# Embedding and dense feature interaction tower with a three-layer MLP

A Trainium2 kernel in raw Bass, and a series of changes to it. Each change is traced through the code, then its result is given.

The kernel takes 128 samples per tile and runs the tiles through a software pipeline on five engines. GPSIMD gathers 26 embedding rows per sample into `emb`. The Tensor engine transposes, mixes, projects and forms pairwise products in PSUM banks, while the Scalar and Vector engines evacuate the banks, take norms and rescale. Weights are centred and folded once, in `prepare_*` and `fold*` calls placed ahead of the loops and inside their first two passes. Every engine runs its own program, and only counted semaphores such as `prod_done`, `gw_done` and `wlt_ready` order one engine's reads and writes against another's.

## The inputs

The reference program's inputs, by name, type and shape:

~~~text
r_dense_t: float32 [2048, 256]
ids: int32 [2048, 26]
tbl_0: float32 [12500, 64]
tbl_1: float32 [125000, 64]
tbl_2: float32 [1000, 64]
tbl_3: float32 [1250, 64]
tbl_4: float32 [1000, 64]
tbl_5: float32 [1000, 64]
tbl_6: float32 [12500, 64]
tbl_7: float32 [12500, 64]
tbl_8: float32 [12500, 64]
tbl_9: float32 [1000, 64]
tbl_10: float32 [1250, 64]
tbl_11: float32 [1000, 64]
tbl_12: float32 [1000, 64]
tbl_13: float32 [1000, 64]
tbl_14: float32 [1250, 64]
tbl_15: float32 [12500, 64]
tbl_16: float32 [1000, 64]
tbl_17: float32 [12500, 64]
tbl_18: float32 [1250, 64]
tbl_19: float32 [125000, 64]
tbl_20: float32 [125000, 64]
tbl_21: float32 [1250, 64]
tbl_22: float32 [1000, 64]
tbl_23: float32 [1000, 64]
tbl_24: float32 [1250, 64]
tbl_25: float32 [1250, 64]
W_top1: float32 [768, 512]
b_top1: float32 [512]
W_top2: float32 [512, 256]
b_top2: float32 [256]
W_top3: float32 [256, 1]
L0_rec_Wd: float32 [128, 256]
L0_rec_gd: float32 [128]
L0_rec_bd: float32 [128]
L0_rec_Ws: float32 [128, 64]
L0_rec_gs: float32 [128]
L0_rec_bs: float32 [128]
L0_rec_Wsi: float32 [32, 26]
L0_rec_gsi: float32 [32]
L0_rec_bsi: float32 [32]
L0_rec_Wl: float32 [512, 528]
L0_rec_gl: float32 [512]
L0_rec_bl: float32 [512]
~~~

## The kernel

This version passes the check below. Parts that the changes do not touch are left out, as marked.

~~~python
from contextlib import ExitStack
import concourse.bass as bass
from concourse import mybir
FP32 = mybir.dt.float32
INT32 = mybir.dt.int32
ALU = mybir.AluOpType
ACT = mybir.ActivationFunctionType
AXX = mybir.AxisListType.X
P = 128
NF, D = 26, 64
E = 128
NP = 32
DD = 256
MAXD, DIMS = 512, 384
H1, H2 = 512, 256
EPS = 1e-5
NQ = 4
NJ = P // NQ
GRAM = NP + 2
ND = NP // 2
PAIR = ND * NP
ROWS = PAIR + 2 * NP
RC = 5
ZB_PAIR = ND * NP
ZB_X = (NP + ND) * NP
BATCHES = [range(0, 4), range(4, 7), range(7, 10), range(10, 13)]
HALVES = [range(0, 14), range(14, 26)]
ACT_FEATURES = 12
ACT_PIECES = 4
GATE = (1, 3, 4, 4)
def tri(i, j):
    return i * (i - 1) // 2 + j
def after(engine, sem, value):
    if value > 0:
        engine.wait_ge(sem, value)
def window(x, first, *dims):
    return bass.AP(x[:, 0:1].tensor, first, [x[:, 0:1].ap[0]] + [list(d) for d in dims])
def tower(nc, a, out):
    T = a["ids"].shape[0] // P
    tables = [a[f"tbl_{f}"] for f in range(NF)]
    with ExitStack() as ctx:
        def sb(name, shape, dt=FP32):
            return ctx.enter_context(nc.sbuf_tensor(name, shape, dt))
        def bank(name, shape):
            return ctx.enter_context(nc.psum_tensor(name, shape, FP32))
        def sem(name):
            return ctx.enter_context(nc.semaphore(name))
        ws = sb("ws", [P, D]); wsi = sb("wsi", [NP, NF]); wd = sb("wd", [P, DD])
        gs = sb("gs", [P, 1]); bs = sb("bs", [P, 1]); gd = sb("gd", [P, 1]); bd = sb("bd", [P, 1])
        gsi = sb("gsi", [P, NP]); bsi = sb("bsi", [P, NP]); gl = sb("gl", [P, 3]); bl = sb("bl", [P, 3])
# ... lines 51 to 53 left out
        ones = sb("ones", [P, P]); eps = sb("eps", [P, 1])
        wsc = sb("wsc", [P, 2, D]); wsg = sb("wsg", [P, 2, D])
        gram_w = sb("gram_w", [P, P]); projw = sb("projw", [P, E]); mix = sb("mix", [P, NQ * NP])
        bias_y = sb("bias_y", [P, NP]); wdt = sb("wdt", [P, 2, E]); wlt = sb("wlt", [P, RC, MAXD])
        wsq = sb("wsq", [P, 4, ROWS]); wex = sb("wex", [P, 4, 2 * NP])
        twice = sb("twice", [P, 2, 2 * NP]); gain = sb("gain", [P, ROWS]); gain_t = sb("gain_t", [P, RC])
        u1 = sb("u1", [P, 4, NP + 1]); u2 = sb("u2", [P, 4, NP]); u3 = sb("u3", [P, 4, NP])
        wmean = sb("wmean", [P, RC]); b1p = sb("b1p", [P, 4])
        idx = sb("idx", [P, T, NF], INT32)
        emb = [sb(f"emb{h}", [P, NF, D]) for h in range(2)]
        nrm = sb("nrm", [P, D, NP])
        byn = [sb(f"byn{h}", [P, NJ, D]) for h in range(2)]
        embt = sb("embt", [P, 4, P]); prod = [sb(f"prod{h}", [P, 8, D]) for h in range(2)]
        var_n = sb("var_n", [P, NF]); var_m = sb("var_m", [P, NF]); std_n = sb("std_n", [P, NF]); rstd_n = sb("rstd_n", [P, NF])
        mixed = [sb(f"mixed{h}", [P, 512]) for h in range(2)]
        yb = [sb(f"yb{h}", [P, 2, 16, NP]) for h in range(2)]
        sq = sb("sq", [P, 2, 16, NP])
        var_y = [sb(f"var_y{h}", [P, 32]) for h in range(2)]
        std_y = [sb(f"std_y{h}", [P, 32]) for h in range(2)]
        rstd_y = [sb(f"rstd_y{h}", [P, 32]) for h in range(2)]
        V = [sb(f"V{h}", [P, 2, 4, 4, NQ, GRAM]) for h in range(2)]
# ... lines 75 to 86 left out
        wtmp = scratch[:, 4 * 528:4 * 528 + 2 * ND * 2 * NP].rearrange("p (o d c) -> p o d c", o=2, d=ND)
        b_a, b_mix, b_y, b_z = bank("b_a", [P, 512]), bank("b_mix", [P, 512]), bank("b_y", [P, 2, 512]), bank("b_z", [P, 512])
        b_x, b_l0, b_l1 = bank("b_x", [P, 512]), bank("b_l0", [P, 512]), bank("b_l1", [P, 512])
        b_l = [b_l0, b_l1]
        w_rec, w_x, w_mlp, w_wl = sem("w_rec"), sem("w_x"), sem("w_mlp"), sem("w_wl")
        ident_ready, center_ready, const_chain = sem("ident_ready"), sem("center_ready"), sem("const_chain")
        wsc_mm, mixw_mm, gramw_mm, projw_mm, biasy_mm, wdt_mm, b1p_mm, gain_mm, wlt_mm = (
            sem("wsc_mm"), sem("mixw_mm"), sem("gramw_mm"), sem("projw_mm"), sem("biasy_mm"), sem("wdt_mm"), sem("b1p_mm"),
            sem("gain_mm"), sem("wlt_mm"))
        wsc_ready, mixw_ready, gramw_ready, projw_ready, wdt_ready, mlp_ready, wsq_zero, wsq_act, wsq_ready, gain_ready, wlt_ready = (
            sem("wsc_ready"), sem("mixw_ready"), sem("gramw_ready"), sem("projw_ready"), sem("wdt_ready"), sem("mlp_ready"),
            sem("wsq_zero"), sem("wsq_act"), sem("wsq_ready"), sem("gain_ready"), sem("wlt_ready"))
        idx_loaded = [sem(f"idx_loaded{h}") for h in range(2)]
        gathered = [[sem(f"gathered{h}{b}") for b in range(4)] for h in range(2)]
        emb_transposed, embt_copied, gw_done = sem("emb_transposed"), sem("embt_copied"), sem("gw_done")
        prod_done, varn_done, varm_done, stdn_done, rstdn_done, nrm_ready, act_nrm, byn_ready = (
            sem("prod_done"), sem("varn_done"), sem("varm_done"), sem("stdn_done"), sem("rstdn_done"), sem("nrm_ready"), sem("act_nrm"), sem("byn_ready"))
        mix_done, mixed_copied, proj_done = sem("mix_done"), sem("mixed_copied"), sem("proj_done")
        y_biased, y_squared, vary_done, stdy_done, rstdy_done, y_scaled = (
            sem("y_biased"), sem("y_squared"), sem("vary_done"), sem("stdy_done"), sem("rstdy_done"), sem("y_scaled"))
        gram_done, zs_copied, zb_ready, zt_done, zt_copied = (
            sem("gram_done"), sem("zs_copied"), sem("zb_ready"), sem("zt_done"), sem("zt_copied"))
        dense_loaded = [sem(f"dense_loaded{h}") for h in range(2)]
        x_transposed, dt_copied, x_projected, x_step, x_std, x_rstd, xn_done, xt_done, x_copied = (
            sem("x_transposed"), sem("dt_copied"), sem("x_projected"), sem("x_step"), sem("x_std"), sem("x_rstd"), sem("xn_done"),
            sem("xt_done"), sem("x_copied"))
        o_done, o_step, o_std, o_rstd, z_ready, zz_done, zz_copied = (
            sem("o_done"), sem("o_step"), sem("o_std"), sem("o_rstd"), sem("z_ready"), sem("zz_done"), sem("zz_copied"))
        h1_done, h1_relued, h2_done, h2_relued, y_done, y_copied, out_stored = (
            sem("h1_done"), sem("h1_relued"), sem("h2_done"), sem("h2_relued"), sem("y_done"), sem("y_copied"), sem("out_stored"))
        N_REC, N_X, N_MLP, N_WL = 4, 3, 8, 3
# ... lines 118 to 120 left out
        def column(x):
            return x.rearrange("(p o) -> p o", o=1)
        def features(b):
            return range(2 * BATCHES[b][0], 2 * BATCHES[b][-1] + 2)
        def real(t):
            return 0 <= t < T
# ... lines 127 to 138 left out
            def load(dst, src, s, slow=False):
                sp.dma_start(dst, src, allow_slow_non_contiguous=slow).then_inc(s, 16)
# ... lines 141 to 169 left out
        def _(pool):
            nc.gpsimd.memset(ident[:, :], 0.0).then_inc(ident_ready, 1)
            pool.wait_ge(ident_ready, 1)
            nc.gpsimd.affine_select(out=ident[:, :], in_=ident[:, :], compare_op=ALU.not_equal, fill=1.0, base=0,
                                    pattern=[[-1, P]], channel_multiplier=1).then_inc(ident_ready, 1)
            for t in range(T):
                if t < 2:
                    pool.wait_ge(idx_loaded[t], 16)
                for b in range(4):
                    after(pool, nrm_ready, 2 * (t - 2) + b // 2 + 1)
                    if b == 0:
                        after(pool, act_nrm, ACT_PIECES * (t - 1))
                    after(pool, gram_done, 4 * (t - 2) + GATE[b])
                    for f in features(b):
                        pool.indirect_dma_start(out=emb[t % 2][:, f, :], out_offset=None, in_=tables[f],
                                                in_offset=bass.IndirectOffsetOnAxis(ap=idx[:, t, f:f + 1], axis=0)
                                                ).then_inc(gathered[t % 2][b], 16)
        @block.tensor
        def _(pe):
            def prepare():
                pe.wait_ge(w_rec, 16 * N_REC)
                pe.wait_ge(center_ready, 1)
                nc.tensor.matmul(b_a[:, 0:D], center[:, :], ws[:, :], start=True, stop=True).then_inc(wsc_mm, 1)
                nc.tensor.matmul(b_x[0:NF, 0:NP], wsi[:, :], center_p[:, :], start=True, stop=True).then_inc(mixw_mm, 1)
                pe.wait_ge(wsc_ready, 1)
                both = wsc[:, :, :].rearrange("p a d -> p (a d)")
                nc.tensor.matmul(b_y[:, 0, 0:P], both, both, start=True, stop=True).then_inc(gramw_mm, 1)
                nc.tensor.transpose(b_y[:, 1, 0:E], wsg[:, :, :].rearrange("p a d -> p (a d)"), ident[:, :]).then_inc(projw_mm, 1)
                pe.wait_ge(mixw_ready, 1)
                nc.tensor.matmul(b_z[:, 0:NP], ones[0:NF, :], mix[0:NF, 0:NP], start=True, stop=True).then_inc(biasy_mm, 1)
                pe.wait_ge(w_x, 16 * N_X)
                for c in range(2):
                    last = nc.tensor.matmul(b_mix[:, c * E:(c + 1) * E], wd[:, c * P:(c + 1) * P], center[:, :], start=True, stop=True)
                last.then_inc(wdt_mm, 1)
            def prepare_b1():
                pe.wait_ge(w_mlp, 16 * N_MLP)
                for m in range(4):
                    for c in range(3):
                        last = nc.tensor.matmul(b_l0[:, m:m + 1], w1[:, c, m * P:(m + 1) * P], bl[:, c:c + 1],
                                                start=(c == 0), stop=(c == 2))
                last.then_inc(b1p_mm, 1)
            def prepare_gain():
                pe.wait_ge(wsq_ready, 1)
                for c in range(RC):
                    n = min(P, ROWS - c * P)
                    last = nc.tensor.matmul(b_l1[0:n, c:c + 1], gain[:, c * P:c * P + n], ident[:, 0:1], start=True, stop=True)
                last.then_inc(gain_mm, 1)
            def prepare_wlt(c):
                if c == 0:
                    pe.wait_ge(mlp_ready, 1)
                if c == 1:
                    pe.wait_ge(gain_ready, 1)
                after(pe, wlt_ready, c - 1)
                for oc in range(4):
                    o = slice(oc * P, (oc + 1) * P)
                    if c < RC - 1:
                        last = nc.tensor.transpose(b_l[c % 2][:, o], wsq[:, oc, c * P:(c + 1) * P], ident[:, :])
                    else:
                        nc.tensor.transpose(b_l[c % 2][0:64, o], wsq[:, oc, PAIR:ROWS], ident[:, :], tile_position=(0, 0))
                        last = nc.tensor.matmul(b_l[c % 2][64:128, o], wex[:, oc, :], ident[:, :], start=True, stop=True, tile_position=(0, 64))
                last.then_inc(wlt_mm, 1)
            def transposes(t, b):
                pe.wait_ge(gathered[t % 2][b], 16 * len(features(b)) * (t // 2 + 1))
                after(pe, prod_done, 4 * t + b)
                for n, c in enumerate(BATCHES[b]):
                    last = nc.tensor.transpose(b_a[:, n * P:(n + 1) * P], emb[t % 2][:, 2 * c:2 * c + 2, :].rearrange("p n d -> p (n d)"),
                                               ident[:, :])
                last.then_inc(emb_transposed, 1)
            def norms(t, b):
                if t == 0 and b == 0:
                    pe.wait_ge(gramw_ready, 1)
                pe.wait_ge(embt_copied, 4 * t + b + 1)
                for n, c in enumerate(BATCHES[b]):
                    last = nc.tensor.matmul(b_a[:, n * P:(n + 1) * P], embt[:, n, :], gram_w[:, :], start=True, stop=True)
                last.then_inc(gw_done, 1)
            def mix_features(t, c):
                if c == 0:
                    pe.wait_ge(byn_ready, 2 * (t + 1))
                after(pe, mixed_copied, 4 * t + c)
                for m in range(4):
                    j = 8 * c + 2 * m
                    last = nc.tensor.matmul(b_mix[:, m * P:(m + 1) * P], byn[t % 2][:, j:j + 2, :].rearrange("p j d -> p (j d)"),
                                            mix[:, :], start=True, stop=True)
                last.then_inc(mix_done, 1)
            def project(t, c):
                if t == 0 and c == 0:
                    pe.wait_ge(projw_ready, 2)
                pe.wait_ge(mixed_copied, 4 * t + c + 1)
                after(pe, y_biased, 4 * t + c)
                for j2 in range(2):
                    r = slice(64 * j2, 64 * j2 + 64)
                    last = nc.tensor.matmul(b_y[:, j2, :], projw[r, :], mixed[c % 2][r, :], start=True, stop=True,
                                            tile_position=(64 * j2, 0))
                last.then_inc(proj_done, 1)
            def gram(t, c):
                if c == 0:
                    pe.wait_ge(x_copied, 2 * (t + 1))
                pe.wait_ge(y_scaled, 4 * t + c + 1)
                after(pe, zs_copied, 4 * t + c)
                for j in range(8):
                    for q in range(NQ):
                        v = V[t % 2][:, j % 2, c, j // 2, q, :]
                        last = nc.tensor.matmul(b_z[32 * q:32 * q + 32, GRAM * j:GRAM * (j + 1)], v[:, 0:NP], v, start=True, stop=True)
                last.then_inc(gram_done, 1)
            def dense_transposes(t):
                pe.wait_ge(dense_loaded[t % 2], 16 * (t // 2 + 1))
# ... lines 276 to 281 left out
            def dense_project(t):
                if t == 0:
                    pe.wait_ge(wdt_ready, 1)
                pe.wait_ge(dt_copied, t + 1)
                for f in range(2):
                    last = nc.tensor.matmul(b_x[:, 2 * P:3 * P], dt[t % 5][:, f, :], wdt[:, f, :], start=(f == 0), stop=(f == 1))
                last.then_inc(x_projected, 1)
            def dense_back(t):
                pe.wait_ge(xn_done, t + 1)
                nc.tensor.transpose(b_x[:, 3 * P:4 * P], xn[:, :], ident[:, :]).then_inc(xt_done, 1)
            def pair_rows(t):
                if t == 0:
                    pe.wait_ge(wlt_ready, RC)
                pe.wait_ge(zb_ready, 3 * (t + 1))
                after(pe, h1_relued, 4 * (t - 1) + 2)
                for c in range(4):
                    last = nc.tensor.transpose(b_l0[:, c * P:(c + 1) * P], zb[:, ZB_PAIR + c * P:ZB_PAIR + (c + 1) * P], ident[:, :])
                last.then_inc(zt_done, 1)
            def x_rows(t):
                pe.wait_ge(zt_copied, 2 * t + 1)
                nc.tensor.transpose(b_l0[0:64, 0:P], zb[:, ZB_X:ZB_X + 2 * NP], ident[:, :], tile_position=(0, 0))
                nc.tensor.matmul(b_l0[64:96, 0:P], ones[:, 0:32], xt[t % 3][:, :], start=True, stop=True, tile_position=(0, 64)).then_inc(zt_done, 1)
            def interact(t):
                pe.wait_ge(zt_copied, 2 * t + 1)
                after(pe, y_copied, t)
                for c in range(RC - 1):
                    nc.tensor.matmul(b_l1[:, :], zt[:, c, :], wlt[:, c, :], start=(c == 0), stop=False)
            def interact_x(t):
                pe.wait_ge(zt_copied, 2 * (t + 1))
                nc.tensor.matmul(b_l1[:, :], zt[:, RC - 1, :], wlt[:, RC - 1, :], start=False, stop=True).then_inc(o_done, 1)
            def interact_back(t):
                pe.wait_ge(z_ready, t + 1)
# ... lines 314 to 316 left out
            def layer1(t, k):
                pe.wait_ge(zz_copied, t + 1)
                for m in (2 * k, 2 * k + 1):
                    dst = b_l[k][:, (m % 2) * P:(m % 2 + 1) * P]
                    for n, c in enumerate((3, 4, 0, 1, 2)):
                        rhs = dt[t % 5][:, c - 3, :] if c > 2 else z_t[:, c, :]
                        last = nc.tensor.matmul(dst, w1[:, c, m * P:(m + 1) * P], rhs, start=(n == 0), stop=(n == 4))
                last.then_inc(h1_done, 1)
            def layer2(t):
                pe.wait_ge(h1_relued, 4 * (t + 1))
                for m in range(2):
                    for c in range(4):
                        last = nc.tensor.matmul(b_l1[:, (m + 2) * P:(m + 3) * P], w2[:, c, m * P:(m + 1) * P], h1[:, c, :],
                                                start=(c == 0), stop=(c == 3))
                last.then_inc(h2_done, 1)
            def layer3(t):
                pe.wait_ge(h2_relued, 2 * (t + 1))
                for c in range(2):
                    last = nc.tensor.matmul(b_l1[:, 0:P], w3p[:, c, :], h2[:, c, :], start=(c == 0), stop=(c == 1))
                last.then_inc(y_done, 1)
            prepare()
            for u in range(T + 3):
                t0, t1, t2, t3 = u, u - 1, u - 2, u - 3
                if real(t0):
                    transposes(t0, 0)
                    norms(t0, 0)
                if real(t1):
                    mix_features(t1, 0)
                if real(t2):
                    gram(t2, 3)
                if real(t1):
                    project(t1, 0)
                    mix_features(t1, 1)
                if u == 1:
                    prepare_wlt(0)
                if real(t3):
                    layer2(t3)
                if real(t0):
                    transposes(t0, 1)
                if real(t1):
                    mix_features(t1, 2)
                    project(t1, 1)
                if u == 1:
                    prepare_wlt(1)
                if real(t2):
                    pair_rows(t2)
                if real(t0):
                    norms(t0, 1)
                if u == 1:
                    prepare_wlt(2)
                if real(t3):
                    layer3(t3)
                if real(t1):
                    dense_back(t1)
                if real(t2):
                    x_rows(t2)
                if real(t1):
                    project(t1, 2)
                if real(t2):
                    interact(t2)
                if real(t0):
                    transposes(t0, 2)
                if real(t1):
                    gram(t1, 0)
                if u == 1:
                    prepare_wlt(3)
                if real(t2):
                    interact_x(t2)
                if real(t0):
                    norms(t0, 2)
                if u == 0:
                    prepare_b1()
                if u == 1:
                    prepare_wlt(4)
                if real(t1):
                    mix_features(t1, 3)
                    project(t1, 3)
                if real(t0):
                    dense_transposes(t0)
                    transposes(t0, 3)
                if real(t2):
                    interact_back(t2)
                if real(t0):
                    norms(t0, 3)
                if real(t1):
                    gram(t1, 1)
                if real(t2):
                    layer1(t2, 0)
                if real(t1):
                    gram(t1, 2)
                if real(t0):
                    dense_project(t0)
                if u == 0:
                    prepare_gain()
                if real(t2):
                    layer1(t2, 1)
        @block.scalar
        def _(act):
            act.dma_start(wl[:, :, :], a["L0_rec_Wl"].rearrange("(c p) r -> p c r", p=P)).then_inc(w_wl, 16)
            act.dma_start(gsi[:, :], a["L0_rec_gsi"].rearrange("(o p) -> o p", o=1).broadcast_to([P, NP])).then_inc(w_wl, 16)
            act.dma_start(bsi[:, :], a["L0_rec_bsi"].rearrange("(o p) -> o p", o=1).broadcast_to([P, NP])).then_inc(w_wl, 16)
            def prepare_wsq():
                act.wait_ge(wsq_zero, 1)
                act.wait_ge(w_wl, 16 * N_WL)
                for dst, src in wsq_copies(1):
                    last = nc.scalar.activation(dst, src, ACT.Copy)
                last.then_inc(wsq_act, 1)
            def copy_embt(t, b):
                n = len(BATCHES[b])
                act.wait_ge(emb_transposed, 4 * t + b + 1)
                after(act, gw_done, 4 * t + b)
                nc.scalar.activation(embt[:, 0:n, :], b_a[:, 0:n * P].rearrange("p (c l) -> p c l", l=P), ACT.Copy).then_inc(embt_copied, 1)
            def deviation_n(t, k):
                f = HALVES[k]
                act.wait_ge(varm_done, 2 * t + k + 1)
                after(act, rstdn_done, 2 * (t - 1) + k + 1)
                nc.scalar.activation(std_n[:, f[0]:f[-1] + 1], var_m[:, f[0]:f[-1] + 1], ACT.Sqrt, bias=eps[:, 0:1]).then_inc(stdn_done, 1)
            def normalize(t, lo, hi):
                act.wait_ge(rstdn_done, 2 * t + 1)
                after(act, byn_ready, 2 * t)
                for f in range(lo, hi):
                    last = nc.scalar.activation(nrm[:, :, f], emb[t % 2][:, f, :], ACT.Copy, scale=rstd_n[:, f:f + 1])
                last.then_inc(act_nrm, 1)
            def copy_mixed(t, c):
                act.wait_ge(mix_done, 4 * t + c + 1)
                after(act, proj_done, 4 * t + c - 1)
                nc.scalar.activation(mixed[c % 2][:, :], b_mix[:, :], ACT.Copy).then_inc(mixed_copied, 1)
            def square_y(t, c):
                act.wait_ge(y_biased, 4 * t + c + 1)
                after(act, vary_done, 4 * t + c)
                nc.scalar.activation(sq[:, :, :, :], yb[c % 2][:, :, :, :], ACT.Square, scale=NP ** -0.5).then_inc(y_squared, 1)
            def deviation_y(t, c):
                act.wait_ge(vary_done, 4 * t + c + 1)
                after(act, rstdy_done, 4 * t + c - 1)
                nc.scalar.activation(std_y[c % 2][:, :], var_y[c % 2][:, :], ACT.Sqrt, bias=eps[:, 0:1]).then_inc(stdy_done, 1)
            def copy_zs(t, c):
                act.wait_ge(gram_done, 4 * t + c + 1)
                if c == 0:
                    after(act, zb_ready, 3 * (t - 1))
                nc.scalar.activation(zs[t % 2][:, :, 8 * c:8 * c + 8].rearrange("p c j -> p j c"),
                                     b_z[:, 0:8 * GRAM].rearrange("p (j c) -> p j c", c=GRAM), ACT.Copy).then_inc(zs_copied, 1)
            def copy_dt(t):
                act.wait_ge(x_transposed, t + 1)
                after(act, h1_done, 2 * (t - 4))
                nc.scalar.activation(dt[t % 5][:, :, :], b_x[:, 0:2 * P].rearrange("p (f b) -> p f b", f=2), ACT.Copy).then_inc(dt_copied, 1)
            def deviation_x(t):
                act.wait_ge(x_projected, t + 1)
# ... lines 464 to 466 left out
                after(act, x_rstd, t)
                nc.scalar.activation(sd_x[:, :], ss_x[:, :], ACT.Sqrt, bias=eps[:, 0:1], scale=1.0 / E).then_inc(x_std, 1)
            def scale_x(t):
                act.wait_ge(x_rstd, t + 1)
                after(act, xt_done, t)
                nc.scalar.activation(xn[:, :], b_x[:, 2 * P:3 * P], ACT.Copy, scale=r_x[:, 0:1]).then_inc(xn_done, 1)
            def copy_x(t):
                act.wait_ge(xt_done, t + 1)
# ... lines 475 to 479 left out
                nc.scalar.activation(V[t % 2][:, :, :, :, :, NP].rearrange("e h c m q -> e q (c m) h"),
                                     src.rearrange("e (q a h) -> e q a h", q=NQ, h=2), ACT.Identity, scale=gd[:, 0:1], bias=bd[:, 0:1]
                                     ).then_inc(x_copied, 1)
                nc.scalar.activation(xt[t % 3][:, :], src, ACT.Identity, scale=gd[:, 0:1], bias=bd[:, 0:1]).then_inc(x_copied, 1)
            def copy_pairs(t):
                act.wait_ge(zt_done, 2 * t + 1)
                after(act, o_done, t)
                nc.scalar.activation(zt[:, 0:4, :], b_l0[:, :].rearrange("p (c b) -> p c b", c=4), ACT.Copy).then_inc(zt_copied, 1)
            def copy_x_rows(t):
                act.wait_ge(zt_done, 2 * t + 2)
                nc.scalar.activation(zt[0:96, 4, :], b_l0[0:96, 0:P], ACT.Copy).then_inc(zt_copied, 1)
            def deviation_o(t):
                act.wait_ge(o_done, t + 1)
# ... lines 493 to 495 left out
                after(act, o_rstd, t)
                nc.scalar.activation(sd_o[:, :], ss_o[:, :], ACT.Sqrt, bias=eps[:, 0:1], scale=1.0 / MAXD).then_inc(o_std, 1)
            def scale_o(t):
                act.wait_ge(o_rstd, t + 1)
                after(act, zz_done, t)
                nc.scalar.activation(z[:, :], b_l1[:, 0:DIMS], ACT.Copy, scale=r_o[:, 0:1]).then_inc(z_ready, 1)
            def copy_z(t):
                act.wait_ge(zz_done, t + 1)
                after(act, h1_done, 2 * t)
                nc.scalar.activation(z_t[:, :, :], b_l0[:, 0:DIMS].rearrange("p (c b) -> p c b", c=3), ACT.Copy).then_inc(zz_copied, 1)
            def relu1(t, k):
                act.wait_ge(h1_done, 2 * t + k + 1)
# ... lines 508 to 515 left out
            def copy_y(t):
                act.wait_ge(y_done, t + 1)
                nc.scalar.activation(y_sb[:, t, :], b_l1[0:1, 0:P], ACT.Copy).then_inc(y_copied, 1)
            prepare_wsq()
            for u in range(T + 3):
# ... lines 521 to 593 left out
        def _(dve):
            chain = [0]
            def link(ins):
                chain[0] += 1
                ins.then_inc(const_chain, 1)
                dve.wait_ge(const_chain, chain[0])
            def prepare():
# ... lines 601 to 604 left out
                nc.vector.tensor_scalar(center[:, :], ident[:, :], -1.0 / E, None, ALU.add)
                nc.vector.tensor_scalar(center_p[:, :], ident[0:NP, 0:NP], -1.0 / NP, None, ALU.add).then_inc(center_ready, 1)
                nc.vector.memset(eps[:, :], EPS)
                nc.vector.memset(wsq[:, :, :], 0.0).then_inc(wsq_zero, 1)
# ... lines 609 to 625 left out
                dve.wait_ge(biasy_mm, 1)
                nc.vector.tensor_scalar(bias_y[:, :], b_z[:, 0:NP], bs[:, 0:1], None, ALU.mult).then_inc(projw_ready, 1)
                dve.wait_ge(wdt_mm, 1)
                nc.vector.tensor_copy(wdt[:, :, :], b_mix[:, 0:2 * E].rearrange("p (c e) -> p c e", c=2)).then_inc(wdt_ready, 1)
# ... lines 630 to 632 left out
                nc.vector.memset(V[0][:, :, :, :, :, NP + 1], 1.0)
            def prepare_mlp():
                dve.wait_ge(w_mlp, 16 * N_MLP)
                dve.wait_ge(b1p_mm, 1)
                nc.vector.tensor_tensor(b1p[:, :], b_l0[:, 0:4], b1[:, :], ALU.add)
                for c in range(3):
                    nc.vector.tensor_scalar(w1[:, c, :], w1[:, c, :], gl[:, c:c + 1], None, ALU.mult)
                nc.vector.tensor_copy(w3p[:, :, 0], w3[:, :]).then_inc(mlp_ready, 1)
            def prepare_wsq():
                dve.wait_ge(wsq_zero, 1)
                dve.wait_ge(w_wl, 16 * N_WL)
                for dst, src in wsq_copies(0):
                    last = nc.vector.tensor_copy(dst, src)
                link(last)
                link(nc.vector.memset(wex[:, :, :], 0.0))
            def fold(k):
                o = slice(2 * k, 2 * k + 2)
                w = wsq[:, o, 0:PAIR].rearrange("k o (d c) -> k o d c", c=NP)
                if k == 0:
                    dve.wait_ge(wsq_act, 1)
                    nc.vector.tensor_copy(twice[:, 0, 0:NP], bsi[:, :])
                    nc.vector.tensor_copy(twice[:, 0, NP:2 * NP], bsi[:, :])
                    nc.vector.tensor_copy(twice[:, 1, 0:NP], gsi[:, :])
                    link(nc.vector.tensor_copy(twice[:, 1, NP:2 * NP], gsi[:, :]))
                by_c = bsi[:, :].unsqueeze(1).unsqueeze(1).broadcast_to([P, 2, ND, NP])
                by_p = window(twice, 1, (0, 2), (1, ND), (1, NP))
                link(nc.vector.tensor_tensor(wtmp[:, :, :, 0:NP], w, by_p, ALU.mult))
                link(nc.vector.tensor_reduce(u1[:, o, 0:NP], wtmp[:, :, :, 0:NP].rearrange("k o d c -> k o c d"), AXX, ALU.add))
                nc.vector.tensor_tensor(wtmp[:, :, :, 0:NP], w, by_c, ALU.mult)
                link(nc.vector.tensor_tensor(wtmp[:, :, :, NP:2 * NP], w, by_c, ALU.mult))
                moved = window(V[1], 4 * 528 + NP - 1, (2 * PAIR, 2), (1, NP), (2 * NP - 1, ND))
                link(nc.vector.tensor_reduce(u2[:, o, :], moved, AXX, ALU.add))
                link(nc.vector.tensor_tensor(wtmp[:, :, 0, 0:NP], wsq[:, o, PAIR:PAIR + NP],
                                             bsi[:, :].unsqueeze(1).broadcast_to([P, 2, NP]), ALU.mult))
                link(nc.vector.tensor_reduce(u1[:, o, NP:NP + 1], wtmp[:, :, 0, 0:NP], AXX, ALU.add))
            def fold_sums():
                link(nc.vector.tensor_tensor(wsq[:, :, PAIR + NP:ROWS], u1[:, :, 0:NP], u2[:, :, :], ALU.add))
                link(nc.vector.tensor_tensor(u3[:, :, :], u2[:, :, :], bsi[:, :].unsqueeze(1).broadcast_to([P, 4, NP]), ALU.mult))
                link(nc.vector.tensor_reduce(wex[:, :, NP:NP + 1], u3[:, :, :], AXX, ALU.add))
                link(nc.vector.tensor_scalar(wex[:, :, NP:NP + 1], wex[:, :, NP:NP + 1], float(E), None, ALU.mult))
                nc.vector.tensor_copy(wex[:, :, 0:1], u1[:, :, NP:NP + 1])
                g = gain[:, 0:PAIR].rearrange("k (d c) -> k d c", c=NP)
                nc.vector.tensor_tensor(g, gsi[:, :].unsqueeze(1).broadcast_to([P, ND, NP]),
                                        window(twice, 2 * NP + 1, (1, ND), (1, NP)), ALU.mult)
                nc.vector.tensor_copy(gain[:, PAIR:ROWS].rearrange("k (c p) -> k c p", p=NP),
                                      gsi[:, :].unsqueeze(1).broadcast_to([P, 2, NP])).then_inc(wsq_ready, 1)
                nc.vector.memset(V[1][:, :, :, :, :, NP + 1], 1.0)
            def prepare_gain():
                dve.wait_ge(gain_mm, 1)
                nc.vector.tensor_copy(gain_t[:, 0:4], b_l1[:, 0:4])
                nc.vector.tensor_copy(gain_t[0:64, 4:5], b_l1[0:64, 4:5])
                link(nc.vector.memset(gain_t[64:128, 4:5], 1.0))
                nc.vector.tensor_copy(u3[:, 0, 0:1], gain_t[:, 0:1]).then_inc(gain_ready, 1)
            def prepare_wlt(c):
                dve.wait_ge(wlt_mm, c + 1)
                link(nc.vector.tensor_reduce(wmean[:, c:c + 1], b_l[c % 2][:, :], AXX, ALU.add))
                link(nc.vector.tensor_scalar(wmean[:, c:c + 1], wmean[:, c:c + 1], -1.0 / MAXD, None, ALU.mult))
                nc.vector.tensor_scalar(wlt[:, c, :], b_l[c % 2][:, :], wmean[:, c:c + 1], gain_t[:, c:c + 1], ALU.add, ALU.mult
                                        ).then_inc(wlt_ready, 1)
            def norms(t, b):
                n = len(features(b))
                f0 = features(b)[0]
                dve.wait_ge(gw_done, 4 * t + b + 1)
                after(dve, varn_done, 4 * t + b - 1)
                nc.vector.tensor_tensor(prod[b % 2][:, 0:n, :], b_a[:, 0:n * D].rearrange("p (n d) -> p n d", d=D),
                                        emb[t % 2][:, f0:f0 + n, :], ALU.mult).then_inc(prod_done, 1)
                dve.wait_ge(prod_done, 4 * t + b + 1)
                after(dve, varm_done, 2 * (t - 1) + b // 2 + 1)
                nc.vector.tensor_reduce(var_n[:, f0:f0 + n], prod[b % 2][:, 0:n, :], AXX, ALU.add).then_inc(varn_done, 1)
            def bound_n(t, k):
                f = HALVES[k]
                dve.wait_ge(varn_done, 4 * t + 2 * k + 2)
                after(dve, stdn_done, 2 * (t - 1) + k + 1)
                nc.vector.tensor_scalar(var_m[:, f[0]:f[-1] + 1], var_n[:, f[0]:f[-1] + 1], 0.0, None, ALU.max).then_inc(varm_done, 1)
            def normalize(t, k):
                f0, n = HALVES[k][0], len(HALVES[k])
                dve.wait_ge(stdn_done, 2 * t + k + 1)
                after(dve, nrm_ready, 2 * (t - 1) + k + 1)
                if k == 0:
                    after(dve, act_nrm, ACT_PIECES * t)
                nc.vector.reciprocal(rstd_n[:, f0:f0 + n], std_n[:, f0:f0 + n]).then_inc(rstdn_done, 1)
                dve.wait_ge(rstdn_done, 2 * t + k + 1)
                after(dve, byn_ready, 2 * t)
                for f in range(max(f0, ACT_FEATURES), f0 + n, 2):
                    last = nc.vector.tensor_tensor(nrm[:, :, f:f + 2].rearrange("p d n -> p n d"), emb[t % 2][:, f:f + 2, :],
                                                   rstd_n[:, f:f + 2].unsqueeze(2).broadcast_to([P, 2, D]), ALU.mult)
                last.then_inc(nrm_ready, 1)
            def shuffle(t):
                dve.wait_ge(nrm_ready, 2 * (t + 1))
                dve.wait_ge(act_nrm, ACT_PIECES * (t + 1))
                after(dve, mix_done, 4 * (t - 1))
                for k in range(2):
                    d = slice(k * D // 2, (k + 1) * D // 2)
                    nc.vector.transpose(byn[t % 2][:, :, d].rearrange("p j d -> p d j"), nrm[:, d, :]).then_inc(byn_ready, 1)
            def add_bias(t, c):
                dve.wait_ge(proj_done, 4 * t + c + 1)
                after(dve, y_scaled, 4 * t + c - 1)
                nc.vector.tensor_tensor(yb[c % 2][:, :, :, :].rearrange("e h s p -> e (h s) p"),
                                        b_y[:, :, :].rearrange("e h (s p) -> e (h s) p", p=NP),
                                        bias_y[:, :].unsqueeze(1).broadcast_to([P, 32, NP]), ALU.add).then_inc(y_biased, 1)
            def variance(t, c):
                dve.wait_ge(y_squared, 4 * t + c + 1)
                after(dve, stdy_done, 4 * t + c - 1)
                nc.vector.tensor_reduce(var_y[c % 2][:, :], sq[:, :, :, :].rearrange("e h s p -> e (h s) p"), AXX, ALU.add).then_inc(vary_done, 1)
            def scale(t, c):
                dve.wait_ge(stdy_done, 4 * t + c + 1)
                after(dve, y_scaled, 4 * t + c - 1)
                nc.vector.reciprocal(rstd_y[c % 2][:, :], std_y[c % 2][:, :]).then_inc(rstdy_done, 1)
                dve.wait_ge(rstdy_done, 4 * t + c + 1)
                after(dve, gram_done, 4 * (t - 2) + c + 1)
                for j2 in range(2):
                    for m in range(0, 4, 2):
                        s = 16 * j2 + 4 * m
                        last = nc.vector.tensor_tensor(V[t % 2][:, j2, c, m:m + 2, :, 0:NP].rearrange("e m q p -> e (m q) p"),
                                                       yb[c % 2][:, j2, 4 * m:4 * m + 8, :],
                                                       rstd_y[c % 2][:, s:s + 8].unsqueeze(2).broadcast_to([P, 8, NP]), ALU.mult)
                last.then_inc(y_scaled, 1)
# ... lines 750 to 757 left out
            def recip_x(t):
                dve.wait_ge(x_std, t + 1)
                after(dve, xn_done, t)
                nc.vector.reciprocal(r_x[:, :], sd_x[:, :]).then_inc(x_rstd, 1)
            def recip_o(t):
                dve.wait_ge(o_std, t + 1)
                after(dve, z_ready, t)
                nc.vector.reciprocal(r_o[:, :], sd_o[:, :]).then_inc(o_rstd, 1)
            prepare()
            prepare_wsq()
            for u in range(T + 2):
                t0, t1, t2 = u, u - 1, u - 2
                if real(t0):
                    norms(t0, 0)
                if u == 0:
                    fold(0)
                if real(t1):
                    add_bias(t1, 0)
                if real(t2):
                    by_sample(t2)
                if real(t1):
                    variance(t1, 0)
                    add_bias(t1, 1)
                if u == 1:
                    prepare_wlt(0)
                if real(t0):
                    norms(t0, 1)
                if u == 0:
                    fold(1)
                if u == 1:
                    prepare_wlt(1)
                if real(t1):
                    scale(t1, 0)
                    add_bias(t1, 2)
                if u == 1:
                    prepare_wlt(2)
                if real(t0):
                    bound_n(t0, 0)
                if real(t1):
                    variance(t1, 1)
                    scale(t1, 1)
                    variance(t1, 2)
                if real(t0):
                    norms(t0, 2)
                    normalize(t0, 0)
                if u == 0:
                    prepare_mlp()
                    fold_sums()
                if u == 1:
                    prepare_wlt(3)
                if real(t2):
                    recip_o(t2)
                if real(t1):
                    add_bias(t1, 3)
                    scale(t1, 2)
                if u == 1:
                    prepare_wlt(4)
                if real(t0):
                    norms(t0, 3)
                    bound_n(t0, 1)
                if real(t1):
                    variance(t1, 3)
                if real(t0):
                    normalize(t0, 1)
                    shuffle(t0)
                if real(t1):
                    scale(t1, 3)
                if real(t0):
                    recip_x(t0)
                if u == 0:
                    prepare_gain()
_NAMES = (["r_dense_t", "ids"] + [f"tbl_{f}" for f in range(NF)] + ["W_top1", "b_top1", "W_top2", "b_top2", "W_top3"]
          + [f"L0_rec_{n}" for n in ("Wd", "gd", "bd", "Ws", "gs", "bs", "Wsi", "gsi", "bsi", "Wl", "gl", "bl")])
def kernel(**inputs):
    import numpy as np
    import concourse.bacc as bacc
    from concourse.bass_utils import run_bass_kernel_spmd
    nc = bacc.Bacc("TRN2", target_bir_lowering=False, num_devices=1)
    arrays, aps = {}, {}
    for name in _NAMES:
        x = np.ascontiguousarray(inputs[name])
        arrays[f"in_{name}"] = x
        aps[name] = nc.dram_tensor(f"in_{name}", x.shape, mybir.dt.from_np(x.dtype), kind="ExternalInput").ap()
    out = nc.dram_tensor("out_y", (inputs["ids"].shape[0], 1), FP32, kind="ExternalOutput").ap()
    tower(nc, aps, out)
    result = run_bass_kernel_spmd(nc, [arrays], core_ids=[0])
    return result.results[0]["out_y"]
~~~

## The check

Each version is built for the chip and then run in the instruction-level simulator with its race detector on. The run must end, and the outputs must be finite and agree with the reference within bounds. A version can fail by a data race (a PSUM bank conflict among them), a semaphore race, a deadlock, NaN or inf, wrong values, a read of memory that it has not written, or a refusal by the build. The simulator fills memory that was never written with NaN and refuses most reads of bytes that still belong to an earlier tile.

## Change 1, to the kernel above

~~~diff
--- before.py
+++ after.py
@@ -27,7 +27,7 @@
 HALVES = [range(0, 14), range(14, 26)]
 ACT_FEATURES = 12
 ACT_PIECES = 4
-GATE = (1, 3, 4, 4)
+NE = 3
 def tri(i, j):
     return i * (i - 1) // 2 + j
 def after(engine, sem, value):
@@ -60,7 +60,7 @@
         u1 = sb("u1", [P, 4, NP + 1]); u2 = sb("u2", [P, 4, NP]); u3 = sb("u3", [P, 4, NP])
         wmean = sb("wmean", [P, RC]); b1p = sb("b1p", [P, 4])
         idx = sb("idx", [P, T, NF], INT32)
-        emb = [sb(f"emb{h}", [P, NF, D]) for h in range(2)]
+        emb = [sb(f"emb{h}", [P, NF, D]) for h in range(NE)]
         nrm = sb("nrm", [P, D, NP])
         byn = [sb(f"byn{h}", [P, NJ, D]) for h in range(2)]
         embt = sb("embt", [P, 4, P]); prod = [sb(f"prod{h}", [P, 8, D]) for h in range(2)]
@@ -97,7 +97,7 @@
             sem("wsc_ready"), sem("mixw_ready"), sem("gramw_ready"), sem("projw_ready"), sem("wdt_ready"), sem("mlp_ready"),
             sem("wsq_zero"), sem("wsq_act"), sem("wsq_ready"), sem("gain_ready"), sem("wlt_ready"))
         idx_loaded = [sem(f"idx_loaded{h}") for h in range(2)]
-        gathered = [[sem(f"gathered{h}{b}") for b in range(4)] for h in range(2)]
+        gathered = [[sem(f"gathered{h}{b}") for b in range(4)] for h in range(NE)]
         emb_transposed, embt_copied, gw_done = sem("emb_transposed"), sem("embt_copied"), sem("gw_done")
         prod_done, varn_done, varm_done, stdn_done, rstdn_done, nrm_ready, act_nrm, byn_ready = (
             sem("prod_done"), sem("varn_done"), sem("varm_done"), sem("stdn_done"), sem("rstdn_done"), sem("nrm_ready"), sem("act_nrm"), sem("byn_ready"))
@@ -176,14 +176,13 @@
                 if t < 2:
                     pool.wait_ge(idx_loaded[t], 16)
                 for b in range(4):
-                    after(pool, nrm_ready, 2 * (t - 2) + b // 2 + 1)
+                    after(pool, nrm_ready, 2 * (t - NE) + b // 2 + 1)
                     if b == 0:
-                        after(pool, act_nrm, ACT_PIECES * (t - 1))
-                    after(pool, gram_done, 4 * (t - 2) + GATE[b])
+                        after(pool, act_nrm, ACT_PIECES * (t - NE + 1))
                     for f in features(b):
-                        pool.indirect_dma_start(out=emb[t % 2][:, f, :], out_offset=None, in_=tables[f],
+                        pool.indirect_dma_start(out=emb[t % NE][:, f, :], out_offset=None, in_=tables[f],
                                                 in_offset=bass.IndirectOffsetOnAxis(ap=idx[:, t, f:f + 1], axis=0)
-                                                ).then_inc(gathered[t % 2][b], 16)
+                                                ).then_inc(gathered[t % NE][b], 16)
         @block.tensor
         def _(pe):
             def prepare():
@@ -229,10 +228,10 @@
                         last = nc.tensor.matmul(b_l[c % 2][64:128, o], wex[:, oc, :], ident[:, :], start=True, stop=True, tile_position=(0, 64))
                 last.then_inc(wlt_mm, 1)
             def transposes(t, b):
-                pe.wait_ge(gathered[t % 2][b], 16 * len(features(b)) * (t // 2 + 1))
+                pe.wait_ge(gathered[t % NE][b], 16 * len(features(b)) * (t // NE + 1))
                 after(pe, prod_done, 4 * t + b)
                 for n, c in enumerate(BATCHES[b]):
-                    last = nc.tensor.transpose(b_a[:, n * P:(n + 1) * P], emb[t % 2][:, 2 * c:2 * c + 2, :].rearrange("p n d -> p (n d)"),
+                    last = nc.tensor.transpose(b_a[:, n * P:(n + 1) * P], emb[t % NE][:, 2 * c:2 * c + 2, :].rearrange("p n d -> p (n d)"),
                                                ident[:, :])
                 last.then_inc(emb_transposed, 1)
             def norms(t, b):
@@ -435,7 +434,7 @@
                 act.wait_ge(rstdn_done, 2 * t + 1)
                 after(act, byn_ready, 2 * t)
                 for f in range(lo, hi):
-                    last = nc.scalar.activation(nrm[:, :, f], emb[t % 2][:, f, :], ACT.Copy, scale=rstd_n[:, f:f + 1])
+                    last = nc.scalar.activation(nrm[:, :, f], emb[t % NE][:, f, :], ACT.Copy, scale=rstd_n[:, f:f + 1])
                 last.then_inc(act_nrm, 1)
             def copy_mixed(t, c):
                 act.wait_ge(mix_done, 4 * t + c + 1)
@@ -695,7 +694,7 @@
                 dve.wait_ge(gw_done, 4 * t + b + 1)
                 after(dve, varn_done, 4 * t + b - 1)
                 nc.vector.tensor_tensor(prod[b % 2][:, 0:n, :], b_a[:, 0:n * D].rearrange("p (n d) -> p n d", d=D),
-                                        emb[t % 2][:, f0:f0 + n, :], ALU.mult).then_inc(prod_done, 1)
+                                        emb[t % NE][:, f0:f0 + n, :], ALU.mult).then_inc(prod_done, 1)
                 dve.wait_ge(prod_done, 4 * t + b + 1)
                 after(dve, varm_done, 2 * (t - 1) + b // 2 + 1)
                 nc.vector.tensor_reduce(var_n[:, f0:f0 + n], prod[b % 2][:, 0:n, :], AXX, ALU.add).then_inc(varn_done, 1)
@@ -714,7 +713,7 @@
                 dve.wait_ge(rstdn_done, 2 * t + k + 1)
                 after(dve, byn_ready, 2 * t)
                 for f in range(max(f0, ACT_FEATURES), f0 + n, 2):
-                    last = nc.vector.tensor_tensor(nrm[:, :, f:f + 2].rearrange("p d n -> p n d"), emb[t % 2][:, f:f + 2, :],
+                    last = nc.vector.tensor_tensor(nrm[:, :, f:f + 2].rearrange("p d n -> p n d"), emb[t % NE][:, f:f + 2, :],
                                                    rstd_n[:, f:f + 2].unsqueeze(2).broadcast_to([P, 2, D]), ALU.mult)
                 last.then_inc(nrm_ready, 1)
             def shuffle(t):
~~~

The change gives `emb` and `gathered` three rotating buffers through `NE` instead of two, and drops the `gram_done` wait with `GATE` from the gather loop. Two things are to be checked: whether the `nrm_ready` and `act_nrm` waits cover every reader of `emb[t % NE]` before a gather overwrites it, and whether the `gathered[t % NE][b]` counts in `transposes` match the gathers into that buffer.

Batches 0 to 3 hold features 0–7, 8–13, 14–19 and 20–25, and `HALVES` splits at 14, so `b // 2` is the half that holds batch b. Tile t lands on the buffer of tile t − 3. `2 * (t - NE) + b // 2 + 1` on `nrm_ready` is reached by the Vector engine's `normalize(t - 3, b // 2)`. That call waited on `stdn_done`, hence on `varm_done` and both `varn_done` counts of the half. Behind each stand `prod_done`, `gw_done`, `embt_copied` and `emb_transposed`, so products and transposes have finished too.

The Scalar engine's copies raise `act_nrm`, and `ACT_PIECES * (t - NE + 1)` at b = 0 asks for every piece through tile t − 3. For t ≤ 2 both values are at most 0 and the buffers are fresh. `gram` reads `V`, never `emb`, so every reader stays covered.

Each gather adds 16, giving 128 for batch 0 and 96 for the others. Tile t is use `t // NE + 1` of its buffer, and the wait asks for that whole total. Tile t + 3 cannot add early, because its gathers wait for tile t's `nrm_ready`.

Verdict: it passes the check.

Result: the version passed the check.

## Change 2, on top of change 1

~~~diff
--- before.py
+++ after.py
@@ -769,7 +769,9 @@
                 if real(t0):
                     norms(t0, 0)
                 if u == 0:
-                    fold(0)
+                    fold(1)
+                    prepare_mlp()
+                    fold_sums()
                 if real(t1):
                     add_bias(t1, 0)
                 if real(t2):
@@ -777,8 +779,6 @@
                 if real(t1):
                     variance(t1, 0)
                     add_bias(t1, 1)
-                if u == 1:
-                    prepare_wlt(0)
                 if real(t0):
                     norms(t0, 1)
                 if u == 0:
~~~

In the Vector engine's first pass the change puts `fold(1)`, `prepare_mlp` and `fold_sums` where `fold(0)` stood, and it removes that engine's `prepare_wlt(0)` call. Two things are to be checked: whether `twice` and all of `u1` and `u2` are written before `fold(1)` and `fold_sums` read them, and whether `b1p_mm` can reach 1 before the Vector engine runs `norms(t0, 1)`.

The writes to `twice` in `fold` stand under `if k == 0:`. The Vector engine's first pass now runs `norms(0, 0)` and then `fold(1)`, and no `fold(0)` call remains. With k = 1 the branch is skipped. The first instruction of `fold(1)` multiplies `w` by `by_p`, which is `window(twice, 1, (0, 2), (1, ND), (1, NP))`, so it reads `twice` before anything has filled it. The sums have a gap as well: `fold(1)` writes rows 2 and 3 of `u1` and `u2`, while `fold_sums` reads all four.

`b1p_mm` is raised by the Tensor engine's `prepare_b1`, after its `norms(t0, 2)`. Ahead of that, `transposes(0, 2)` waits for `prod_done` at 2. The Vector engine's `norms(0, 0)` gives 1, and the second increment belongs to `norms(0, 1)`, which now stands behind `prepare_mlp`. Since `prepare_mlp` waits for `b1p_mm` at 1, the two engines would block each other.

That circle is a second fault. `fold(1)` precedes `prepare_mlp` in the Vector program and carries no wait on it, so the read of unwritten `twice` is met first.

Verdict: it reads memory that it has not written, or goes out of bounds.

Result: the version read memory that it had not written, or went out of bounds.

~~~text
RuntimeError: Attempt to read data for sbuf tensor twice (id: 38) accessed memory that's uninitialized
~~~

## Change 3, on top of change 1

~~~diff
--- before.py
+++ after.py
@@ -346,8 +346,6 @@
                 if real(t1):
                     project(t1, 0)
                     mix_features(t1, 1)
-                if u == 1:
-                    prepare_wlt(0)
                 if real(t3):
                     layer2(t3)
                 if real(t0):
~~~

The change removes the Tensor engine's call to `prepare_wlt(0)` at `u == 1` and leaves the Vector engine's five `prepare_wlt` calls as they are. Two things are to be checked: whether `b_l[0]` holds chunk 0 of `wsq` when the Vector engine's `prepare_wlt(0)` reads it, and whether `wlt_mm` reaches the count that each Vector `prepare_wlt(c)` waits for.

Before the second pass ends, the printed writers of `b_l0` are `prepare_b1`, which fills columns 0 to 3 of 512, and the even chunks of the Tensor engine's `prepare_wlt`. The call for chunk 0 is gone. The next one the Tensor engine reaches is `prepare_wlt(1)`, after `project(t1, 1)`. It needs `gain_ready` at 1, which the Vector engine raised in its first pass, and `after(pe, wlt_ready, c - 1)` asks for 0. It writes `b_l[1]` and raises `wlt_mm` to 1.

The Vector engine's `prepare_wlt(0)` waits for exactly `wlt_mm` at 1. It is released by chunk 1, and its `tensor_reduce` reads all of `b_l[0][:, :]`. Columns 4 to 511 of that bank have never been written, and columns 0 to 3 still hold the sums of `prepare_b1`.

The count is short throughout: four Tensor calls raise `wlt_mm` to at most 4, while the Vector waits ask for 1 through 5. The wait for 5 could not be met, so `wlt_ready` could not reach `RC` for `pair_rows`. That stop lies four calls later; the unwritten read at the first call is met first.

Verdict: it reads memory that it has not written, or goes out of bounds.

Result: the version read memory that it had not written, or went out of bounds.

~~~text
RuntimeError: Attempt to read data for psum tensor b_l0 (id: 6) accessed memory that's partially uninitialized
~~~

## Change 4, on top of change 1

~~~diff
--- before.py
+++ after.py
@@ -782,9 +782,11 @@
                 if real(t0):
                     norms(t0, 1)
                 if u == 0:
-                    fold(1)
-                if u == 1:
+                    prepare_gain()
+                    prepare_wlt(0)
                     prepare_wlt(1)
+                    prepare_wlt(2)
+                    prepare_wlt(3)
                 if real(t1):
                     scale(t1, 0)
                     add_bias(t1, 2)
~~~

On the Vector engine the change replaces `fold(1)` at `u == 0` with `prepare_gain` and `prepare_wlt(0)` to `prepare_wlt(3)`, and takes `prepare_wlt(1)` out of `u == 1`. Two things are to be checked: whether `gain_mm` can be raised before the Vector engine reaches `fold_sums`, and whether `u1[:, 2:4, :]` and `u2[:, 2:4, :]` are written before `fold_sums` reads them.

`gain_mm` is raised by the Tensor engine's `prepare_gain`, the last preparation call of its first pass, and that call waits for `wsq_ready` at 1. `fold_sums` on the Vector engine raises `wsq_ready`. The Vector order is now `norms(0, 0)`, `fold(0)`, `norms(0, 1)`, `prepare_gain`, with `norms(0, 2)` and `fold_sums` behind. `dve.wait_ge(gain_mm, 1)` therefore precedes the increment on which its own producer depends.

The Tensor engine does not even get that far. `prod_done` stands at 2 after the Vector engine's `norms(0, 1)`. That lets `transposes(0, 2)` through, and then `norms(0, 2)` and `prepare_b1`. `transposes(0, 3)` asks for `prod_done` at 3, which only the Vector engine's `norms(0, 2)` can give. That call is behind `gain_mm`, `gain_mm` is behind `transposes(0, 3)`, and the circle is closed.

As for the sums, `fold(0)` writes `u1[:, 0:2, :]` and `u2[:, 0:2, :]`, and the only call that filled rows 2 and 3 has been removed. `fold_sums` would read those rows unwritten. It lies beyond the blocked wait, so the deadlock comes first.

Verdict: it deadlocks.

Result: the version deadlocked.

~~~text
DeadlockException: Deadlock detected!
simulate(): machine quiescent with 40 timeline(s) still parked — deadlock:
  core 0 I-1517: parked on DeviceAcquire { device: Engine { engine: PE, component: WAIT_STAGE }, role: OTHER, parts: DeviceParts { mask: 65535, mode: 0 } }
  core 0 I-1517: parked on SemWait { wait: SyncWait { sync_type: semaphore, id: 144, ant_name: Some("prod_done"), wait_mode: sem_ge_imm, wait_value: Some(3), wait_reg: None }, receive_overhead_ns: 29 }
  core 0 I-1518: parked on DeviceAcquire { device: Engine { engine: PE, component: WAIT_STAGE }, role: OTHER, parts: DeviceParts { mask: 65535, mode: 0 } }
  core 0 I-1519: parked on DeviceAcquire { device: Engine { engine: PE, component: WAIT_STAGE }, role: OTHER, parts: DeviceParts { mask: 65535, mode: 0 } }
[cut]
~~~

## Change 5, on top of change 1

~~~diff
--- before.py
+++ after.py
@@ -809,8 +809,6 @@
                 if real(t1):
                     add_bias(t1, 3)
                     scale(t1, 2)
-                if u == 1:
-                    prepare_wlt(4)
                 if real(t0):
                     norms(t0, 3)
                     bound_n(t0, 1)
@@ -823,8 +821,6 @@
                     scale(t1, 3)
                 if real(t0):
                     recip_x(t0)
-                if u == 0:
-                    prepare_gain()
 _NAMES = (["r_dense_t", "ids"] + [f"tbl_{f}" for f in range(NF)] + ["W_top1", "b_top1", "W_top2", "b_top2", "W_top3"]
           + [f"L0_rec_{n}" for n in ("Wd", "gd", "bd", "Ws", "gs", "bs", "Wsi", "gsi", "bsi", "Wl", "gl", "bl")])
 def kernel(**inputs):
~~~

The change removes the Vector engine's calls to `prepare_wlt(4)` at `u == 1` and `prepare_gain` at `u == 0`, and leaves the Tensor engine's code alone. Two things are to be checked: whether `gain_t` and `wlt[:, 4, :]` are written before they are read, and whether the Tensor engine's waits on `gain_ready` in `prepare_wlt(1)` and on `wlt_ready` in `pair_rows` can be met.

`gain_t` is filled by the Vector engine's `prepare_gain`, whose only call is removed. Its remaining reader is the last instruction of each `prepare_wlt(c)`, which takes `gain_t[:, c:c + 1]` as a scalar operand. At `u == 1` the Tensor engine's `prepare_wlt(0)` needs only `mlp_ready` at 1, raised in the first pass by `prepare_mlp`. It fills `b_l0` and raises `wlt_mm` to 1. The Vector engine's `prepare_wlt(0)` passes its wait, forms `wmean[:, 0:1]`, and then reads `gain_t[:, 0:1]`, which holds no written byte. `wlt[:, 4, :]` has lost its writer too, though its reader `interact_x` comes a pass later.

The waits fail as well. `gain_ready` is raised only in the removed `prepare_gain`, so it stays 0 and the Tensor engine's `prepare_wlt(1)` cannot pass `pe.wait_ge(gain_ready, 1)`. Four Vector calls are left to raise `wlt_ready`, against the 5 that `pair_rows` asks for.

That block is a second fault. `prepare_wlt(0)` stands ahead of `prepare_wlt(1)` in the Tensor program, so the Vector engine has its `wlt_mm` count and makes the unwritten read first.

Verdict: it reads memory that it has not written, or goes out of bounds.

Result: the version read memory that it had not written, or went out of bounds.

~~~text
RuntimeError: Attempt to read data for sbuf tensor gain_t (id: 40) accessed memory that's uninitialized
~~~

## Change 6, on top of change 1

~~~diff
--- before.py
+++ after.py
@@ -346,8 +346,6 @@
                 if real(t1):
                     project(t1, 0)
                     mix_features(t1, 1)
-                if u == 1:
-                    prepare_wlt(0)
                 if real(t3):
                     layer2(t3)
                 if real(t0):
@@ -355,14 +353,18 @@
                 if real(t1):
                     mix_features(t1, 2)
                     project(t1, 1)
-                if u == 1:
+                if real(t2):
+                    pair_rows(t2)
+                if real(t0):
+                    norms(t0, 1)
+                if u == 0:
+                    prepare_b1()
+                    prepare_gain()
+                    prepare_wlt(0)
                     prepare_wlt(1)
-                if real(t2):
-                    pair_rows(t2)
-                if real(t0):
-                    norms(t0, 1)
-                if u == 1:
                     prepare_wlt(2)
+                    prepare_wlt(3)
+                    prepare_wlt(4)
                 if real(t3):
                     layer3(t3)
                 if real(t1):
@@ -377,16 +379,10 @@
                     transposes(t0, 2)
                 if real(t1):
                     gram(t1, 0)
-                if u == 1:
-                    prepare_wlt(3)
                 if real(t2):
                     interact_x(t2)
                 if real(t0):
                     norms(t0, 2)
-                if u == 0:
-                    prepare_b1()
-                if u == 1:
-                    prepare_wlt(4)
                 if real(t1):
                     mix_features(t1, 3)
                     project(t1, 3)
@@ -405,8 +401,6 @@
                     gram(t1, 2)
                 if real(t0):
                     dense_project(t0)
-                if u == 0:
-                    prepare_gain()
                 if real(t2):
                     layer1(t2, 1)
         @block.scalar
@@ -764,12 +758,15 @@
                 nc.vector.reciprocal(r_o[:, :], sd_o[:, :]).then_inc(o_rstd, 1)
             prepare()
             prepare_wsq()
+            fold(0)
             for u in range(T + 2):
                 t0, t1, t2 = u, u - 1, u - 2
                 if real(t0):
                     norms(t0, 0)
                 if u == 0:
-                    fold(0)
+                    fold(1)
+                    prepare_mlp()
+                    fold_sums()
                 if real(t1):
                     add_bias(t1, 0)
                 if real(t2):
@@ -777,14 +774,14 @@
                 if real(t1):
                     variance(t1, 0)
                     add_bias(t1, 1)
-                if u == 1:
-                    prepare_wlt(0)
                 if real(t0):
                     norms(t0, 1)
                 if u == 0:
-                    fold(1)
-                if u == 1:
+                    prepare_gain()
+                    prepare_wlt(0)
                     prepare_wlt(1)
+                    prepare_wlt(2)
+                    prepare_wlt(3)
                 if real(t1):
                     scale(t1, 0)
                     add_bias(t1, 2)
@@ -809,8 +806,6 @@
                 if real(t1):
                     add_bias(t1, 3)
                     scale(t1, 2)
-                if u == 1:
-                    prepare_wlt(4)
                 if real(t0):
                     norms(t0, 3)
                     bound_n(t0, 1)
@@ -823,8 +818,6 @@
                     scale(t1, 3)
                 if real(t0):
                     recip_x(t0)
-                if u == 0:
-                    prepare_gain()
 _NAMES = (["r_dense_t", "ids"] + [f"tbl_{f}" for f in range(NF)] + ["W_top1", "b_top1", "W_top2", "b_top2", "W_top3"]
           + [f"L0_rec_{n}" for n in ("Wd", "gd", "bd", "Ws", "gs", "bs", "Wsi", "gsi", "bsi", "Wl", "gl", "bl")])
 def kernel(**inputs):
~~~

The change moves the Tensor engine's `prepare_b1`, `prepare_gain` and `prepare_wlt` calls into one block at `u == 0` and rearranges the Vector engine's preparation calls. Two things are to be checked: whether all `RC` chunks of `wlt` are final when `wlt_ready` reaches `RC`, and whether `prepare_mlp` scales `w1` exactly once and reads `b_l0` while it holds the sums from `prepare_b1`.

On the Vector engine the first pass runs `prepare_wlt(0)` to `prepare_wlt(3)`, raising `wlt_ready` to 4. The calls for chunks 2 and 3 at `u == 1` are still there, and no call for chunk 4 remains. `wlt_mm` is already 5, so `prepare_wlt(2)` passes again and raises `wlt_ready` to 5. It reads `b_l0`, which by now holds chunk 4, so `wlt[:, 2, :]` is spoiled.

`pair_rows(0)` asks for `RC`, which is 5, and five increments have come from chunks 0, 1, 2, 3 and 2 again. `interact_x(0)` then takes `wlt[:, RC - 1, :]` as its moving operand, and chunk 4 of `wlt` has never been written.

`prepare_mlp` runs twice in the first pass, so `w1` is multiplied by `gl` twice. The second call follows the Vector engine's `norms(0, 2)`, whose `gw_done` count comes from Tensor work after `prepare_wlt(4)`. The Trainium skill (TensorE) states that matmuls complete in program order, so `b_l0[:, 0:4]` holds chunk 4 by then and `b1p` is wrong. `layer1`, which uses `w1`, stands after `interact_x`, so the unwritten read is met first.

Verdict: it reads memory that it has not written, or goes out of bounds.

Result: the version read memory that it had not written, or went out of bounds.

~~~text
RuntimeError: Attempt to read data for sbuf tensor wlt (id: 35) accessed memory that's uninitialized
~~~
